# A change to a kernel

A Trainium2 kernel in raw Bass. Each change is traced through the code before it is run; then its result is given, and at the end why.

## The inputs

From the reference program:

~~~python
kernel_name = 'mk_metaformer_d1_conv_nchw512_r4_9ae4a3'
~~~

The reference program's inputs, by name, type and shape:

~~~text
x: float32 [16, 128, 48, 48]
L0_conv_norm_w: float32 [128]
L0_conv_norm_b: float32 [128]
L0_conv_fc1_w: float32 [128, 8]
L0_conv_fc1_b: float32 [8]
L0_conv_fc2_w: float32 [8, 128]
L0_conv_fc2_b: float32 [128]
L0_conv_Win: float32 [4, 32, 64]
L0_conv_conv_w: float32 [4, 32, 1, 3, 3]
L0_conv_conv_b: float32 [4, 32]
L0_conv_Wx: float32 [4, 10, 32]
L0_conv_Wdt: float32 [4, 32, 8]
L0_conv_dt_bias: float32 [4, 32]
L0_conv_A_log: float32 [4, 32, 1]
L0_conv_Dp: float32 [4, 32]
L0_conv_onorm_w: float32 [4, 32]
L0_conv_onorm_b: float32 [4, 32]
L0_conv_Wout: float32 [4, 32, 32]
L0_conv_proj_w: float32 [128, 128]
L0_conv_proj_b: float32 [128]
L0_conv_skip_scale: float32 [1]
L0_ffn_gate_weight: float32 [128, 16]
L0_ffn_w1: float32 [16, 128, 128]
L0_ffn_b1: float32 [16, 128]
L0_ffn_w2: float32 [16, 128, 128]
L0_ffn_b2: float32 [16, 128]
~~~

## The kernel

This version passes the check below. Parts that the changes do not touch are left out, as marked.

~~~python
from contextlib import ExitStack
import concourse.bass as bass
from concourse import mybir
ALU = mybir.AluOpType
ACT = mybir.ActivationFunctionType
AX_X = mybir.AxisListType.X
F32 = mybir.dt.float32
U32 = mybir.dt.uint32
I32 = mybir.dt.int32
F16 = mybir.dt.float16
BF16 = mybir.dt.bfloat16
B, C, HH, WW = 16, 128, 48, 48
L = HH * WW
# ... lines 14 to 18 left out
TH = 3
TL = L // TH
CH = TL // 2
# ... lines 22 to 28 left out
TT = NT // TH
# ... lines 30 to 54 left out
FU = 6
ROUNDS = BITS // 2
SEARCH_OPS = 3 * ROUNDS + 11
MATS = ["J128", "CEN128", "CEN32", "J32", "IDENT", "WZ", "WXT", "WDTT", "WB", "WCC", "WOUT", "PROJ", "FC2"]
VECS = ["norm_w", "norm_b", "conv_b", "dt_bias", "A_log", "Dp", "onorm_w", "onorm_b", "proj_b", "fc1_b", "fc2_b",
        "skip", "eps_in", "eps_ln"]
def wait(eng, semaphore, value):
    if not isinstance(value, int) or value > 0:
        eng.wait_ge(semaphore, value)
# ... lines 64 to 68 left out
def slot(psum, s):
    return psum[:, 2 * s:2 * s + 2, 0:CH]
def third(t):
    return slice(t * TL, (t + 1) * TL)
def halves(ap):
    return ap.rearrange("p (a n) -> p a n", a=2)
def done(b, t=TH - 1):
    return b * TH + (t + 1)
def both(b, t=TH - 1):
    return 2 * done(b, t)
# ... lines 79 to 82 left out
def build_program(nc, x, mats, vecs, fc1, gate, winx, convw, w1, b1, w2, b2, out):
# ... lines 84 to 87 left out
    with ExitStack() as keep:
        psum = keep.enter_context(nc.psum_tensor("psum", [128, 8, 512], F32))
        whole(nc, keep, psum, x, mats, vecs, fc1, gate, winx, convw, w1, b1, w2, b2, rows_dram, acc_dram, zero_dram, slots_dram, out)
class Program:
    n6 = n7 = 0
    def bank6(self):
# ... lines 94 to 98 left out
    def nothing(self, *args):
        pass
    load = conv = u = z = zs = exp_tables = pre = clamp = soft = delta = du = decay = spread_b = spread_c = nothing
    dbu = scan = hc = fc1 = relu1 = fc2 = sex = se = nothing
    yc = sq2 = var2 = rstd2 = yn = g = cen1 = sq1 = var1 = rstd1 = xn = xs = stack = nothing
    mix_out = xm_turned = xm = cen3 = sq3 = var3 = rstd3 = proj = pr = x2 = nothing
    tokens = xt = stats = store_acc = moments = rstd4 = nothing
    lg_scale = lg_shift = lg_exp = normalise = lg_norm = store_rows = nothing
    affinity_turn = affinity_copy = affinity_rows = begin_search = count = ahead = total = decide = nothing
    above = cross = bases = ranks = places = places_turn = digits = nothing
# ... lines 109 to 115 stand in the diff
    eng.cen1(b, par, 1)
    eng.sq1(b, 0)
    eng.var1(b, 0)
    eng.sq1(b, 1)
    eng.rstd1(b, 0)
    eng.xn(b, par, 0)
# ... lines 122 to 125 left out
    eng.xn(b, par, 1)
    eng.var1(b, 2)
    eng.rstd1(b, 2)
    eng.xn(b, par, 2)
    for t in range(TH):
        eng.xs(b, par, t)
    for t in range(TH):
        eng.stack(b, par, t)
def step(eng, s, par, mix=True, last=False, search=True, stream=True, older=True, first=False, fin=True):
# ... lines 135 to 188 left out
    def rest(r):
        if stream if r else older:
            k_rest[r] = eng.bank6()
# ... lines 192 to 195 left out
    def blend(r):
        if stream if r else older:
            k_mix[r] = eng.bank6()
# ... lines 199 to 202 left out
    def scatter_mixed(r):
        if stream if r else older:
            eng.scatter_mixed(s, par, r, k_mix[r])
# ... lines 206 to 214 stand in the diff
            eng.flip(s, n, k_flip[n])
    def flipped(n):
        if fin:
            eng.flipped(s, n, k_flip[n])
    def put(n):
        if fin:
            eng.put(s, n, k_flip[n])
# ... lines 222 to 224 left out
    m.clear(s)
# ... lines 226 to 291 left out
    m.conv(s, 2, 5)
    m.z(s, par, 1, 0)
    m.u(s, 2)
    decide(3)
    q.count(s, 4, ka)
    m.delta(s, 0)
    total(4)
    m.z(s, par, 1, 1)
    q.ahead(s, 4)
    turned(1)
    turn(2)
    decide(4)
    q.count(s, 5, ka)
    q.ahead(s, 5)
    m.zs(s, 1)
    layer1(0)
    before(0)
    turned(2)
    m.z(s, par, 2, 0)
    m.du(s, 0)
    total(5)
    decide(5)
    layer2(2)
    weigh(2)
    m.z(s, par, 2, 1)
    m.zs(s, 2)
# ... lines 318 to 336 left out
    total(7)
    raw(0)
    gather(5)
    scatter(3)
    turn_mixed(1)
    turned_mixed(1)
    m.spread_b(s, 0)
    m.clamp(s, 2)
    m.soft(s, 2)
    q.ahead(s, 7)
    decide(7)
    m.delta(s, 1)
    q.count(s, 8, ka)
    layer1(3)
    before(3)
    turn(4)
    gather(7)
    m.dbu(s, 0)
    m.decay(s, 0)
    layer1(2)
    before(2)
    total(8)
    turned(4)
    layer1(4)
    blend(0)
    m.spread_b(s, 1)
    q.ahead(s, 8)
    decide(8)
    gelu(0, 2)
    m.du(s, 1)
    layer2(4)
    m.scan(s, 0)
    q.count(s, 9, ka)
    summed(0)
    scatter_mixed(0)
    m.spread_c(s, 0)
    weigh(4)
    m.delta(s, 2)
    total(9)
    layer2(5)
    m.spread_b(s, 2)
    fetch(0)
    gather(6)
    k2 = m.bank7()
    m.fc2(s, k2)
    q.ahead(s, 9)
    decide(9)
    before(4)
    tables()
    turn(5)
    weigh(5)
    turned(5)
    scale_mixed(1)
    m.dbu(s, 1)
    m.spread_c(s, 1)
    layer2(6)
    q.count(s, 10, ka)
    total(10)
    m.hc(s, 0)
    m.sex(s, k2)
    weigh(6)
    m.yc(s, 0)
    m.du(s, 2)
    q.normalise(s, 0)
    rest(1)
    q.ahead(s, 10)
    decide(10)
    m.dbu(s, 2)
    m.decay(s, 1)
    m.decay(s, 2)
    m.scan(s, 1)
    raw(1)
    q.affinity_rows(s)
    layer1(5)
    before(5)
    m.sq2(s, 0)
    q.count(s, 11, ka)
    turn(6)
    m.spread_c(s, 2)
    scatter(4)
    turn(7)
    turned(6)
    turned(7)
    m.scan(s, 2)
    layer1(6)
    before(6)
    blend(1)
# ... lines 424 to 430 stand in the diff
    m.hc(s, 2)
    total(11)
    fetch(1)
# ... lines 434 to 438 left out
    fetch(2)
# ... lines 440 to 452 left out
    turned_mixed(2)
    scatter(5)
    m.yn(s, 0)
# ... lines 456 to 462 stand in the diff
    m.sq2(s, 1)
    m.var2(s, 1)
    q.count(s, 14, ka)
    scatter(6)
    m.g(s, 0)
    flipped(1)
    put(1)
# ... lines 470 to 484 left out
    kc = q.bank7()
    q.cross(s, kc)
    m.sq2(s, 2)
    scatter_mixed(1)
    m.var2(s, 2)
    m.yn(s, 1)
    rest(2)
    q.normalise(s, 2)
    raw(2)
    layer1(8)
    f.cen1(nxt, other, 0)
    m.rstd2(s, 2)
    q.bases(s, kc)
    turn(9)
    before(8)
    weigh(8)
    turned(9)
    q.ranks(s)
    turn(10)
    m.g(s, 1)
    q.places(s)
    kp = q.bank7()
    q.places_turn(s, kp)
    f.sq1(nxt, 0)
    turned(10)
    m.yn(s, 2)
    f.var1(nxt, 0)
    f.rstd1(nxt, 0)
    q.digits(s, kp)
    f.cen1(nxt, other, 1)
    f.sq1(nxt, 1)
    m.g(s, 2)
    kh0 = q.bank7()
    q.hot(s, 0, kh0)
    gather(13)
    scatter(8)
    layer2(10)
    f.var1(nxt, 1)
# ... lines 523 to 528 left out
    weigh(10)
    summed(2)
    fetch(3)
# ... lines 532 to 538 stand in the diff
    turned(11)
    f.sq1(nxt, 2)
    q.slots_sum(s, 0, kg0)
# ... lines 542 to 548 stand in the diff
    flipped(2)
    f.var1(nxt, 2)
    f.rstd1(nxt, 2)
    f.xn(nxt, other, 1)
# ... lines 553 to 557 left out
    fetch(4)
    f.xn(nxt, other, 2)
    layer1(11)
    before(11)
    put(2)
# ... lines 563 to 621 left out
    m.pr(s, 0)
# ... lines 623 to 626 left out
    scatter(12)
    layer1(13)
    scatter(13)
# ... lines 630 to 636 stand in the diff
    m.pr(s, 1)
    blend(3)
    m.tokens(s, par, 0)
    m.x2(s, par, 1)
    put(3)
    turn(14)
    flipped(4)
    m.rstd3(s, 2)
    m.proj(s, 2)
    m.pr(s, 2)
# ... lines 647 to 660 left out
    m.stats(s, 1)
    m.xt(s, 2)
    m.stats(s, 2)
# ... lines 664 to 670 stand in the diff
    tables()
    ks = q.bank7()
    q.slots_turn(s, ks)
# ... lines 674 to 680 left out
    put(5)
    km = q.bank6()
    q.rows_mixed(s, km)
    q.match(s, par, km)
def image_steps(eng):
    first_norm(eng, 0, 0)
    step(eng, 0, 0, search=False, stream=False, older=False, fin=False)
    step(eng, 1, 1, stream=False, older=False, fin=False)
    step(eng, 2, 0, older=False, first=True, fin=False)
    for s in range(3, 15):
        step(eng, s, s % 2)
    step(eng, 15, 1, last=True)
    step(eng, 16, 0, mix=False)
    step(eng, 17, 1, mix=False, search=False)
    step(eng, 18, 0, mix=False, search=False, stream=False)
def whole(nc, ctx, psum, x, mats, vecs, fc1, gate, winx, convw, w1, b1, w2, b2, rows_dram, acc_dram, zero_dram, slots_dram, out):
    def sb(name, shape, dt=F32):
        return ctx.enter_context(nc.sbuf_tensor(name, shape, dt))
    m_all = sb("m_all", [128, len(MATS), 128])
    M = {n: m_all[:, i, :] for i, n in enumerate(MATS)}
    v_all = sb("v_all", [128, len(VECS)])
    V = {n: v_all[:, i:i + 1] for i, n in enumerate(VECS)}
# ... lines 703 to 710 left out
    a_neg, fc2_neg, proj_c, a_exp = (vx[:, i:i + 1] for i in range(4))
    X = [sb(f"X{i}", [128, L]) for i in range(2)]
# ... lines 713 to 717 left out
    RS = [sb(f"RS{i}", [128, TL]) for i in range(2)]
    U = sb("U", [128, L])
    ZS = sb("ZS", [128, L])
    CL = sb("CL", [128, L])
    DH = sb("DH", [128, L])
    DU = sb("DU", [128, L])
# ... lines 724 to 781 left out
    FT = [sb(f"FT{i}", [128, 3, C]) for i in range(2)]
    FB = [sb(f"FB{i}", [128, 3, C]) for i in range(2)]
    OT = [sb(f"OT{i}", [128, 3 * 128]) for i in range(2)]
    names = ("consts ints prep_exp prep_vec prep_mm prep_done border_zero b2_parts tables_done bits_made weights "
             "cen1_pe sq1 var1_pe ln1 rstd1 xn xs conv_pe u z_pe zs "
             "pre_pe clamped sp_exp sp_ln delta decay bc_pe du dbu cc_pe h hc se_add se_done "
             "yc_pe sq2 var2_pe ln2 rstd2 yn g out_pe xm_turned xm cen3_pe sq3 var3_pe ln3 rstd3 proj_pe pr x2 "
# ... lines 789 to 795 stand in the diff
        for n, c in (("x_loaded", 2), ("gathered", NG), ("mixed", 2), ("fetched", 2), ("put", 2), ("acc_added", 2),
                     ("stacked", TH)))
    block = ctx.enter_context(nc.Block())
    bank6, bank7 = psum[:, 6, :], psum[:, 7, :]
    at_q, at_r = bank7[:, 478:478 + QD], bank7[:, 494:494 + RD]
    NORM1, NORM2, TAIL = (1, 2, 1), (0, 1, 0), (2, 0, 1)
# ... lines 802 to 806 left out
    def _(sp):
# ... lines 808 to 814 left out
        sp.dma_start(X[0][:], x[0]).then_inc(x_loaded[0], 16)
# ... lines 816 to 818 left out
        for i in range(2):
            sp.dma_start(acc_dram[i][SPARE:SPARE + 128], LR[:]).then_inc(S["spare"], 16)
        sp.dma_start(zero_dram.rearrange("(i p) c -> p i c", p=128), LR[:].unsqueeze(1).to_broadcast([128, NT, C])).then_inc(S["spare"], 16)
        sp.dma_start(w1s[:], w1).then_inc(S["weights"], 16)
        sp.dma_start(w2s[:], w2).then_inc(S["weights"], 16)
        class Sync(Program):
            engine = sp
            def load(self, b, par):
                wait(sp, S["tokens_pe"], (b - 1) * TH)
                sp.sem_inc(S["sp_turn"], 1)
                sp.dma_start(X[par][:], x[b]).then_inc(x_loaded[par], 16)
            def stack(self, b, par, t):
                sp.wait_ge(S["xs"], done(b))
                sp.sem_inc(S["sp_turn"], 1)
# ... lines 833 to 837 left out
            def clear(self, s):
                sp.wait_ge(S["spare"], 48)
                sp.sem_inc(S["sp_turn"], 1)
                sp.dma_start(acc_of[1][s], zero_dram.rearrange("(i p) c -> p i c", p=128)).then_inc(S["cleared"], 16)
            def store_acc(self, s):
                sp.wait_ge(S["xt"], done(s))
                sp.sem_inc(S["sp_turn"], 1)
                sp.dma_start(acc_of[0][s], XT[:, :, 0:C]).then_inc(S["acc_stored"], 16)
            def store_rows(self, s, par):
                wait(sp, S["kept"], (s - 2) * E)
                sp.sem_inc(S["sp_turn"], 1)
                wait(sp, S["normed"], s * TH)
                wait(sp, S["aff_rows"], s)
                sp.dma_start(rows_of[1 - par], XT[:]).then_inc(S["rows_stored"], 16)
            def store_slots(self, s, k):
                sp.wait_ge(S["bank7_clear"], k)
                sp.sem_inc(S["sp_turn"], 1)
                sp.dma_start(slots_dram[s - 1, 0:128 * 2 * EG * RD].rearrange("(p c) -> p c", p=128),
                             IX[:]).then_inc(S["slots_stored"], 16)
                wait(sp, S["slots_stored"], s * 16)
                sp.wait_ge(S["spare"], 48)
                sp.sem_inc(S["sp_turn"], 1)
# ... lines 860 to 870 left out
            def fetch(self, s, n, k):
# ... lines 872 to 876 left out
                sp.sem_inc(S["sp_turn"], 1)
                for part, acc in ((FT, acc_of[0]), (FB, acc_of[1])):
                    sp.dma_start(part[n % 2][:], acc[s - 3, :, 3 * n:3 * n + 3, :]).then_inc(fetched[n % 2], 16)
            def put(self, s, n, k):
                sp.wait_ge(S["bank6_clear"], k)
                sp.sem_inc(S["sp_turn"], 1)
# ... lines 883 to 887 left out
    def _(pool):
# ... lines 889 to 903 left out
        class Gather(Program):
# ... lines 905 to 911 left out
                pool.sem_inc(S["pool_turn"], 1)
# ... lines 913 to 922 left out
            def scatter(self, s, par, j, k):
# ... lines 924 to 926 left out
                wait(pool, S["cleared"] if to else S["acc_stored"], (img + 1) * 16)
                pool.wait_ge(S["bank6_clear"], k)
                wait(pool, acc_added[to], added(img, e))
                pool.sem_inc(S["pool_turn"], 1)
                for c in range(2):
                    col = (e // EG * 2 + c) * EG + e % EG
                    nc.gpsimd.indirect_dma_start(acc_dram[to], bass.IndirectOffsetOnAxis(IDA[of][:, col:col + 1], 0),
                                                 Y[e % NY][:, c, :], None, compute_op=ALU.add).then_inc(acc_added[to], 16)
            def scatter_mixed(self, s, par, r, k):
                img, of, n = (s - 2, par, r - 1) if r else (s - 3, 1 - par, QUADS - 1)
                wait(pool, S["matched"], img + 1)
                pool.wait_ge(S["bank6_clear"], k)
                to = n % 2
                wait(pool, S["cleared"] if to else S["acc_stored"], (img + 1) * 16)
                wait(pool, acc_added[to], added_mixed(img, n))
                pool.sem_inc(S["pool_turn"], 1)
                nc.gpsimd.indirect_dma_start(acc_dram[to], bass.IndirectOffsetOnAxis(IDM[of][:, n:n + 1], 0), YM[r % 2][:],
                                             None, compute_op=ALU.add).then_inc(acc_added[to], 16)
        pool.wait_ge(S["spare"], 48)
# ... lines 946 to 949 left out
    def _(act):
        act.preload_act_table_set("natural_log_exp_and_others")
        act.wait_ge(S["consts"], 16 * 19)
        nc.scalar.activation(a_exp, V["A_log"], ACT.Exp).then_inc(S["prep_exp"], 1)
        act.wait_ge(S["prep_done"], 4)
        act.wait_ge(S["border_zero"], 5)
        class Scalar(Program):
# ... lines 957 to 959 left out
            def rstd(self, ln, ps, b, t, out_sem, eps, scale=1.0):
                nc.scalar.activation(halves(RS[t % 2][:]), slot(psum, ps), ACT.Ln, bias=V[eps],
                                     scale=scale).then_inc(S[ln], 1)
                wait(act, S[ln], done(b, t))
                nc.scalar.activation(RS[t % 2][:], RS[t % 2][:], ACT.Exp, scale=-0.5).then_inc(S[out_sem], 1)
            def square(self, ps, t, out_sem):
                nc.scalar.activation(halves(SQ[t % 2][:]), slot(psum, ps), ACT.Square).then_inc(S[out_sem], 1)
            def u(self, s, t):
                act.wait_ge(S["conv_pe"], done(s, t))
                nc.scalar.activation(halves(U[:, third(t)]), slot(psum, t), ACT.Silu, bias=V["conv_b"]).then_inc(S["u"], 1)
            def zs(self, s, t):
                act.wait_ge(S["z_pe"], done(s, t))
                nc.scalar.activation(halves(ZS[:, third(t)]), slot(psum, t), ACT.Silu).then_inc(S["zs"], 1)
            def soft(self, s, t):
                act.wait_ge(S["clamped"], done(s, t))
                nc.scalar.activation(CL[:, third(t)], CL[:, third(t)], ACT.Exp).then_inc(S["sp_exp"], 1)
                act.wait_ge(S["sp_exp"], done(s, t))
# ... lines 977 to 983 stand in the diff
                                     scale=1.0 / L).then_inc(S["bank7_clear"], 1)
            def sex(self, s, k):
                act.wait_ge(S["bank7_pe"], k)
                nc.scalar.activation(sex[:], bank7[:, 0:1], ACT.Exp, bias=fc2_neg, scale=-1.0).then_inc(S["bank7_clear"], 1)
            def sq2(self, s, t):
                act.wait_ge(S["yc_pe"], done(s, t))
                self.square(NORM2[t], t, "sq2")
# ... lines 991 to 993 left out
            def sq1(self, b, t):
                act.wait_ge(S["cen1_pe"], done(b, t))
                if t == 0:
                    wait(act, S["var2_pe"], b * TH)
                self.square(NORM1[t], t, "sq1")
            def rstd1(self, b, t):
                act.wait_ge(S["var1_pe"], done(b, t))
                self.rstd("ln1", 0, b, t, "rstd1", "eps_in", 1.0 + 1e-5)
            def xs(self, b, par, t):
                act.wait_ge(S["xn"], both(b))
# ... lines 1004 to 1011 left out
            def rstd3(self, s, t):
                act.wait_ge(S["var3_pe"], done(s, t))
                if t == 2:
                    act.wait_ge(S["pr"], done(s, 0))
                self.rstd("ln3", TAIL[t], s, t, "rstd3", "eps_ln")
            def xt(self, s, t):
                act.wait_ge(S["tokens_pe"], done(s, t))
                wait(act, S["rows_stored"], s * 16)
                nc.scalar.activation(XT[:, TT * t:TT * t + TT, :].rearrange("p (a i) c -> p a (i c)", a=2),
                                     psum[:, 2 * TAIL[t]:2 * TAIL[t] + 2, 0:3 * RW], ACT.Copy).then_inc(S["xt"], 1)
            def rstd4(self, s):
                wait(act, S["moments"], s * 5 + 5)
                nc.scalar.activation(mom[:, 4], mom[:, 3], ACT.Ln, bias=V["eps_ln"], scale=1.0 / C).then_inc(S["r4_ln"], 1)
                wait(act, S["r4_ln"], s + 1)
                nc.scalar.activation(mom[:, 4], mom[:, 4], ACT.Exp, scale=-0.5).then_inc(S["rstd4"], 1)
            def lg_exp(self, s):
                wait(act, S["shifted"], s * 4)
                nc.scalar.activation(LG[:], LG[:], ACT.Exp).then_inc(S["lg_exp"], 1)
# ... lines 1030 to 1074 left out
            def normalise(self, s, t):
# ... lines 1076 to 1078 left out
                for i in range(TT * t, TT * t + TT):
                    last = nc.scalar.activation(XT[:, i, 0:C], XT[:, i, 0:C], ACT.Identity, bias=mom[:, 5, i:i + 1],
                                                scale=mom[:, 4, i:i + 1])
                last.then_inc(S["normed"], 1)
            def flipped(self, s, n, k):
# ... lines 1084 to 1088 left out
    def _(dve):
# ... lines 1090 to 1092 left out
        for dx in range(3):
            v.tensor_tensor(wconv[:, :, dx, :], winxs, convws[:, :, dx, :], ALU.mult).then_inc(S["prep_vec"], 1)
        v.tensor_scalar(skipped[:], M["CEN32"], V["Dp"], None, ALU.mult).then_inc(S["prep_vec"], 1)
        v.tensor_scalar(projw, M["PROJ"], V["norm_w"], None, ALU.mult).then_inc(S["prep_vec"], 1)
        v.tensor_scalar(fc2_neg, V["fc2_b"], -1.0, None, ALU.mult).then_inc(S["prep_vec"], 1)
        dve.wait_ge(S["prep_exp"], 1)
        v.tensor_scalar(a_neg, a_exp, -1.0, None, ALU.mult).then_inc(S["prep_vec"], 1)
        dve.wait_ge(S["prep_mm"], 4)
        v.tensor_copy(wdelta[:], psum[:, 0, 0:128]).then_inc(S["prep_done"], 1)
        v.tensor_copy(projc[:], psum[:, 2, 0:128]).then_inc(S["prep_done"], 1)
        v.tensor_tensor(proj_c, psum[:, 4, 0:1], V["proj_b"], ALU.add).then_inc(S["prep_done"], 1)
        v.tensor_copy(gatec[:], psum[:, 6, 0:E]).then_inc(S["prep_done"], 1)
# ... lines 1105 to 1112 left out
        v.tensor_tensor(before_it[:], sums[:], less, ALU.mult).then_inc(nd, 1)
# ... lines 1114 to 1120 left out
        v.tensor_scalar(own[:, 1:2], place, float(SPARE - 1), None, ALU.add).then_inc(nd, 1)
        for r in range(ROUNDS + 1):
            v.tensor_scalar(bits[:, r], fours, float(2 ** (BITS - 2 - 2 * r)) if r < ROUNDS else 0.0,
                            float(shifted_eight(r - 1)) if r else 0.0, ALU.mult, ALU.add).then_inc(S["bits_made"], 1)
# ... lines 1125 to 1145 left out
        def ps_rows(ps):
            return slot(psum, ps).rearrange("p a (h w) -> p a h w", w=WW)
        class Vector(Program):
            engine = dve
            def clamp(self, s, t):
                dve.wait_ge(S["pre_pe"], done(s, t))
                v.tensor_scalar(halves(CL[:, third(t)]), slot(psum, t), V["dt_bias"], SOFTPLUS_MAX,
# ... lines 1153 to 1179 stand in the diff
                dve.wait_ge(S["bank7_clear"], k)
                v.tensor_scalar(s1[:, 0:1], sex[:], 1.0, None, ALU.add).then_inc(S["se_add"], 1)
                wait(dve, S["se_add"], s * 2 + 1)
                v.reciprocal(s1[:, 1:2], s1[:, 0:1]).then_inc(S["se_add"], 1)
                wait(dve, S["se_add"], s * 2 + 2)
# ... lines 1185 to 1196 stand in the diff
                v.scalar_tensor_tensor(turned_interior(par, t).rearrange("p (a h) w -> p a h w", a=2), ps_rows(NORM1[t])[64:128],
                                       V["norm_w"][64:128], rows(RS[t % 2][64:128, :]), ALU.mult, ALU.mult).then_inc(S["xn"], 1)
                v.scalar_tensor_tensor(interior(par, t)[0:64].rearrange("p (a h) w -> p a h w", a=2), ps_rows(NORM1[t])[0:64],
                                       V["norm_w"][0:64], rows(RS[t % 2][0:64, :]), ALU.mult, ALU.mult).then_inc(S["xn"], 1)
            def xm_turned(self, s, par, t):
                dve.wait_ge(S["out_pe"], done(s, t))
                wait(dve, S["se_done"], s + 1)
                back = U[64:128].rearrange("p (h w) -> p w h", w=WW)[:, 16 * t:16 * t + 16, :]
                v.scalar_tensor_tensor(back.rearrange("p (a w) h -> p a w h", a=2),
                                       interior(par, t)[64:128].rearrange("p (a h) w -> p a h w", a=2),
                                       s1[64:128, 2:3], ps_rows(TAIL[t])[64:128], ALU.mult, ALU.mult).then_inc(S["xm_turned"], 1)
            def xm(self, s, par, t):
                dve.wait_ge(S["out_pe"], done(s, t))
                wait(dve, S["se_done"], s + 1)
                v.scalar_tensor_tensor(rows(U[0:64, third(t)]),
                                       interior(par, t)[0:64].rearrange("p (a h) w -> p a h w", a=2),
                                       s1[0:64, 2:3], ps_rows(TAIL[t])[0:64], ALU.mult, ALU.mult).then_inc(S["xm"], 1)
# ... lines 1214 to 1223 stand in the diff
                for i in range(TT * t, TT * t + TT):
                    last = v.bn_stats(ST[:, i, :], XT[:, i, 0:C])
                last.then_inc(S["stats"], 1)
            def moments(self, s):
# ... lines 1228 to 1230 left out
                v.tensor_tensor(mom[:, 0], st[:, 1], st[:, 4], ALU.add).then_inc(sem, 1)
                v.tensor_tensor(mom[:, 1], st[:, 1], st[:, 4], ALU.subtract).then_inc(sem, 1)
                v.tensor_tensor(mom[:, 2], st[:, 2], st[:, 5], ALU.add).then_inc(sem, 1)
                wait(dve, sem, s * 5 + 2)
                v.tensor_tensor(mom[:, 1], mom[:, 1], mom[:, 1], ALU.mult).then_inc(sem, 1)
                wait(dve, sem, s * 5 + 4)
                v.scalar_tensor_tensor(mom[:, 3], mom[:, 1], C / 4.0, mom[:, 2], ALU.mult, ALU.add).then_inc(sem, 1)
            def lg_scale(self, s):
                wait(dve, S["rstd4"], s)
                v.tensor_tensor(LG[:], XT[:, :, C:RW].rearrange("p (i g) e -> p g i e", g=SG),
                                mom[:, 4].rearrange("p (i g) -> p g i", g=SG).unsqueeze(3).to_broadcast([128, SG, SR, E]),
                                ALU.mult).then_inc(S["shifted"], 1)
            def lg_shift(self, s):
                v.scalar_tensor_tensor(mom[:, 5], mom[:, 0], -0.5, mom[:, 4], ALU.mult, ALU.mult).then_inc(S["shifted"], 1)
# ... lines 1245 to 1249 left out
            def lg_norm(self, s):
                wait(dve, S["lg_exp"], s)
                v.tensor_reduce(lgst[:, 1], LG[:], AX_X, ALU.add).then_inc(S["lg_sum"], 1)
# ... lines 1253 to 1255 left out
                v.tensor_tensor(LG[:], LG[:], lgst[:, 1].unsqueeze(3).to_broadcast([128, SG, SR, E]),
                                ALU.mult).then_inc(S["aff"], 1)
# ... lines 1258 to 1300 left out
            def places(self, s):
                n = 3 * ROUNDS + 6
                wait(dve, S["searched"], self.step_of(s, n))
                v.tensor_tensor(P1, P1, GT1, ALU.mult).then_inc(S["searched"], 1)
                v.tensor_tensor(P2, P2, EQ1, ALU.mult).then_inc(S["searched"], 1)
                wait(dve, S["searched"], self.step_of(s, n + 2))
                v.tensor_tensor(P1, P1, P2, ALU.add).then_inc(S["searched"], 1)
            def digits(self, s, k):
                n = 3 * ROUNDS + 9
                dve.wait_ge(S["bank7_pe"], k)
                v.tensor_scalar(si[:].rearrange("p g i e -> p (g i e)"), bank7[:, 0:SG * SP_], -1.0, None,
                                ALU.add).then_inc(S["bank7_clear"], 1)
# ... lines 1313 to 1327 left out
            def slots_sum(self, s, g, k):
                dve.wait_ge(S["bank7_pe"], k)
                if g == 0:
                    wait(dve, S["slots_stored"], (s - 1) * 16)
                    v.tensor_copy(IX[:], bank7[:, 0:2 * EG * RD]).then_inc(S["bank7_clear"], 1)
                else:
                    v.tensor_tensor(IX[:], bank7[:, 0:2 * EG * RD], IX[:], ALU.add).then_inc(S["bank7_clear"], 1)
            def columns(self, s, par, k):
# ... lines 1336 to 1341 left out
                v.tensor_scalar(IDA[1 - par][:], bank7[:, 0:2 * E], base[:], None, ALU.add).then_inc(S["bank7_clear"], 1)
                dve.wait_ge(S["bank7_clear"], k)
                v.tensor_scalar(base[:], base[:], float(L), None, ALU.add).then_inc(S["indexed"], 1)
            def match(self, s, par, k):
                of, sem = 1 - par, S["at_match"]
                dve.wait_ge(S["bank6_pe"], k)
                wait(dve, S["indexed"], s)
                v.tensor_tensor(EQ[of][:], bank6.rearrange("p (n c) -> p n c", n=QUADS),
                                MT[:].unsqueeze(2).to_broadcast([128, QUADS, 128]), ALU.is_equal).then_inc(S["bank6_clear"], 1)
                dve.wait_ge(S["bank6_clear"], k)
                v.tensor_tensor(scratch, EQ[of][:], later[:].unsqueeze(1).to_broadcast([128, QUADS, 128]),
                                ALU.mult).then_inc(sem, 1)
# ... lines 1354 to 1356 left out
                v.tensor_scalar(FM[:], FM[:], own[:, 0:1], own[:, 1:2], ALU.is_gt, ALU.mult).then_inc(sem, 1)
                wait(dve, sem, (s - 1) * 3 + 3)
                v.tensor_tensor(IDM[of][:], FM[:], MA[:], ALU.max).then_inc(S["matched"], 1)
            def weigh(self, s, j, k):
                img = s - 2 if j >= 4 else s - 3
                e = (j - 4) % E
                dve.wait_ge(S["bank6_pe"], k)
                wait(dve, acc_added[e % 2], landed(img, e - NY))
# ... lines 1365 to 1373 stand in the diff
        mm = nc.tensor.matmul
        def full(ps, weights, src, at=0):
            for a in range(2):
                last = mm(psum[:, 2 * ps + a, 0:CH], weights, src[:, at + a * CH:at + (a + 1) * CH], start=True, stop=True)
# ... lines 1378 to 1380 left out
        mm(psum[:, 0, 0:128], M["WXT"][0:32], M["WDTT"][0:32], start=True, stop=True).then_inc(S["prep_mm"], 1)
        mm(psum[:, 2, 0:128], M["CEN128"], projw, start=True, stop=True).then_inc(S["prep_mm"], 1)
        mm(psum[:, 4, 0:1], M["PROJ"], V["norm_b"], start=True, stop=True).then_inc(S["prep_mm"], 1)
        mm(psum[:, 6, 0:E], M["CEN128"], gates[:], start=True, stop=True).then_inc(S["prep_mm"], 1)
# ... lines 1385 to 1389 left out
        class Tensor(Program):
            engine = pe
            def conv(self, s, t, part):
                a, dx = divmod(part, 3)
                if part == 0:
                    wait(pe, stacked[t], (s + 1) * (3 * KD * 16))
                    wait(pe, S["xt"], s * TH + (-1, 0, -2)[t])
# ... lines 1397 to 1400 left out
                if part == 5:
                    last.then_inc(S["conv_pe"], 1)
            def z(self, s, par, t, a):
                pe.wait_ge(S["u"], done(s, t))
                for k in range(KD):
                    img = XS[par][:].rearrange("p (h w) -> p h w", w=PW)[:, 1:1 + HH, 1:1 + WW]
                    last = mm(psum[32 * k:32 * k + 32, 2 * t + a, 0:CH], M["WZ"][:, 32 * k:32 * k + 32],
# ... lines 1408 to 1410 left out
            def pre(self, s, t):
                pe.wait_ge(S["zs"], done(s, t))
                full(t, wdelta[:], U, t * TL).then_inc(S["pre_pe"], 1)
            def fc1(self, s, par, k):
                wait(pe, S["bank7_clear"], k - 1)
                pe.wait_ge(S["xs"], done(s))
                for n in range(TH):
                    last = mm(bank7[0:R1, 0:1], fc1s[:], zsum[par][:, n:n + 1], start=(n == 0), stop=(n == TH - 1))
                last.then_inc(S["bank7_pe"], 1)
            def fc2(self, s, k):
# ... lines 1421 to 1436 stand in the diff
                    last = mm(to, skipped[:], U[:, cols], start=False, stop=True)
                last.then_inc(S["yc_pe"], 1)
            def var2(self, s, t):
# ... lines 1440 to 1442 left out
                else:
                    wait(pe, S["ln2"], done(s, t - 1))
                full(2, M["J32"], SQ[t % 2]).then_inc(S["var2_pe"], 1)
# ... lines 1446 to 1452 stand in the diff
                    pe.wait_ge(S["xn"], both(b, 0))
                full(NORM1[t], M["CEN128"], X[par], t * TL).then_inc(S["cen1_pe"], 1)
# ... lines 1455 to 1461 stand in the diff
            def mix_out(self, s, t, last_image):
                pe.wait_ge(S["g"], done(s))
# ... lines 1464 to 1472 stand in the diff
                        last = mm(psum[32 * k:32 * k + 32, 2 * TAIL[t] + a, 0:CH], M["WOUT"][:, 32 * k:32 * k + 32],
                                  in_order(k, seq, 2 * t + a), start=True, stop=True)
                last.then_inc(S["out_pe"], 1)
            def cen3(self, s, t):
                pe.wait_ge(S["xm_turned"], done(s))
                pe.wait_ge(S["xm"], done(s, t))
                full(TAIL[t], M["CEN128"], U, t * TL).then_inc(S["cen3_pe"], 1)
            def var3(self, s, t):
                pe.wait_ge(S["sq3"], done(s, t))
                full(TAIL[t], M["J128"], SQ[t % 2]).then_inc(S["var3_pe"], 1)
            def proj(self, s, t):
                pe.wait_ge(S["ln3"], done(s, t))
                full(TAIL[t], projc[:], U, t * TL).then_inc(S["proj_pe"], 1)
            def tokens(self, s, par, t):
                pe.wait_ge(S["x2"], done(s, t))
                for i in range(TT):
                    at = (TT * t + i) * 128
                    tile = psum[:, 2 * TAIL[t] + i // 3, i % 3 * RW:i % 3 * RW + RW]
                    nc.tensor.transpose(tile[:, 0:C], X[par][:, at:at + 128], M["IDENT"])
# ... lines 1492 to 1497 left out
                    last = nc.tensor.transpose(bank7[0:SP_, g * 128:g * 128 + 128], LG[:, g].rearrange("p i e -> p (i e)"), M["IDENT"])
                last.then_inc(S["bank7_pe"], 1)
            def total(self, s, n, k):
                wait(pe, S["bank7_clear"], k - 1)
                wait(pe, S["searched"], (s - 1) * SEARCH_OPS + (3 * n + 2))
                mm(bank7[0:SP_, 0:11], sums[:], cnt[:], start=True, stop=True).then_inc(S["bank7_pe"], 1)
            def cross(self, s, k):
# ... lines 1505 to 1507 left out
                mm(bank7[0:SP_, 2:4], sums[:], cc[:], start=True, stop=True).then_inc(S["bank7_pe"], 1)
# ... lines 1509 to 1524 left out
            def slots_turn(self, s, k):
                wait(pe, S["bank7_clear"], k - 1)
                wait(pe, S["slots_loaded"], s * 128)
                nc.tensor.transpose(bank7[:, 0:128], LR[:], M["IDENT"]).then_inc(S["bank7_pe"], 1)
            def rows_mixed(self, s, k):
                wait(pe, S["bank6_clear"], k - 1)
                wait(pe, S["slots_loaded"], s * 128)
# ... lines 1532 to 1545 left out
            def blend(self, s, r, k, raw):
# ... lines 1547 to 1549 left out
                wait(pe, S["scaled"], img * QUADS + n + 1)
                mm(bank6[:, 0:C], EG4[:], YR[:], start=True, stop=True).then_inc(S["bank6_pe"], 1)
            def turn_mixed(self, s, n, k):
                wait(pe, S["bank6_clear"], k - 1)
                wait(pe, mixed[n % 2], (s - 2) * 32 + (n // 2 + 1) * 16)
                nc.tensor.transpose(bank6[:, 0:4 * SHORT], GM[n % 2][:, 0:C], M["IDENT"]).then_inc(S["bank6_pe"], 1)
            def turn(self, s, j, k):
                wait(pe, S["bank6_clear"], k - 1)
                wait(pe, gathered[j % NG], (s - 2) * (E // NG * 32) + (j // NG + 1) * 32)
                for c in range(2):
                    last = nc.tensor.transpose(bank6[:, c * FULL:(c + 1) * FULL], G[j % NG][:, c, 0:C], M["IDENT"])
                last.then_inc(S["bank6_pe"], 1)
            def layer1(self, s, j, k, turned):
                wait(pe, S["bank7_clear"], k - 1)
                pe.wait_ge(S["bank6_clear"], turned)
                mm(bank7[:, 0:CAP], w1s[:, j, :], PH[:, j % NH, :], start=True, stop=True).then_inc(S["bank7_pe"], 1)
            def layer2(self, s, j, k):
# ... lines 1567 to 1569 left out
                mm(bank6[:, 0:2 * C], pick[:, e:e + 1].to_broadcast([80, FULL]),
                   b2p[:].unsqueeze(1).to_broadcast([80, 2, C]), start=True, stop=False)
                for c in range(2):
                    last = mm(bank6[:, c * C:(c + 1) * C], PH[:, e % NH, c * FULL:(c + 1) * FULL], w2s[:, e, :],
                              start=False, stop=(c == 1))
# ... lines 1575 to 1583 stand in the diff
    import numpy as np
    import concourse.bacc as bacc
    from concourse.bass_utils import run_bass_kernel_spmd as run
# ... lines 1587 to 1596 left out
    m["IDENT"] = np.eye(128, dtype=f32)
    m["J128"] = np.full((128, 128), 1.0 / C, f32)
    m["J32"] = blocks(lambda k: f32(1.0 / DC))
    m["CEN128"] = m["IDENT"] - m["J128"]
    m["CEN32"] = m["IDENT"] - m["J32"]
# ... lines 1602 to 1638 left out
    args = [nc.dram_tensor("in_" + n, a.shape, mybir.dt.from_np(a.dtype), kind="ExternalInput").ap()
# ... lines 1640 to 1644 left out
~~~

## The check

Each version is built for the chip and then run in the instruction-level simulator with its race detector on. The run must end, and the outputs must be finite and agree with the reference within bounds. A version can fail by a data race, a semaphore race, a deadlock, NaN or inf, wrong values, a read of memory that it has not written, or a refusal by the build. The simulator fills memory that was never written with NaN and refuses most reads of bytes that still belong to an earlier tile.

## Change 1, to the kernel above

~~~diff
--- before.py
+++ after.py
@@ -109,7 +109,7 @@
     hot = hot_scale = slots_pe = slots_sum = store_slots = slots_turn = columns = nothing
     rows_mixed = match = scale_mixed = rest = raw = blend = summed = scatter_mixed = nothing
     gather = turn_mixed = turned_mixed = turn = turned = layer1 = before = gelu = layer2 = weigh = scatter = nothing
-    fetch = join = flip = flipped = put = clear = nothing
+    fetch = flip = flipped = put = clear = nothing
 IDLE = Program()
 def first_norm(eng, b, par):
     eng.cen1(b, par, 0)
@@ -206,9 +206,6 @@
     def fetch(n):
         if fin:
             eng.fetch(s, n, k_flip[n - 2])
-    def join(n):
-        if fin:
-            eng.join(s, n)
     def flip(n):
         if fin:
             k_flip[n] = eng.bank6()
@@ -424,7 +421,6 @@
     summed(1)
     layer1(7)
     before(7)
-    join(0)
     flip(0)
     flipped(0)
     m.hc(s, 1)
@@ -456,7 +452,6 @@
     total(13)
     q.ahead(s, 13)
     decide(13)
-    join(1)
     flip(1)
     gather(10)
     turn(8)
@@ -532,7 +527,6 @@
     turn(11)
     f.xn(nxt, other, 0)
     f.cen1(nxt, other, 2)
-    join(3)
     flip(3)
     gather(12)
     f.rstd1(nxt, 1)
@@ -542,7 +536,6 @@
     flipped(3)
     layer1(10)
     before(10)
-    join(2)
     flip(2)
     put(0)
     fetch(5)
@@ -630,7 +623,6 @@
     scatter(14)
     scatter(15)
     m.x2(s, par, 0)
-    join(4)
     flip(4)
     m.rstd3(s, 1)
     m.proj(s, 1)
@@ -664,7 +656,6 @@
     layer1(15)
     before(15)
     put(4)
-    join(5)
     flip(5)
     flipped(5)
     gelu(3, 15)
@@ -789,7 +780,7 @@
              "tokens_pe xt stats moments r4_ln rstd4 shifted lg_exp normed lg_sum lg_rec aff aff_rows "
              "searched hot_scaled indexed kept gelu "
              "bank6_pe bank6_clear bank7_pe bank7_clear "
-             "matched at_match scaled spare pool_turn sp_turn acc_stored cleared joined rows_stored slots_stored slots_loaded").split()
+             "matched at_match scaled spare pool_turn sp_turn acc_stored cleared rows_stored slots_stored slots_loaded").split()
     S = {n: ctx.enter_context(nc.semaphore("m_" + n)) for n in names}
     x_loaded, gathered, mixed, fetched, put_done, acc_added, stacked = (
         [ctx.enter_context(nc.semaphore(f"m_{n}{i}")) for i in range(c)]
@@ -977,7 +968,7 @@
                 nc.scalar.activation(CL[:, third(t)], CL[:, third(t)], ACT.Ln, bias=1.0).then_inc(S["sp_ln"], 1)
             def decay(self, s, t):
                 act.wait_ge(S["delta"], done(s, t))
-                nc.scalar.activation(CL[:, third(t)], DH[:, third(t)], ACT.Exp, scale=a_neg).then_inc(S["decay"], 1)
+                nc.scalar.activation(halves(CL[:, third(t)]), slot(psum, t), ACT.Exp, scale=a_neg).then_inc(S["decay"], 1)
             def relu1(self, s, k):
                 act.wait_ge(S["bank7_pe"], k)
                 nc.scalar.activation(se1[:], bank7[0:R1, 0:1], ACT.Relu, bias=V["fc1_b"][0:R1],
@@ -1153,27 +1144,28 @@
                                 ALU.add, ALU.min).then_inc(S["clamped"], 1)
             def delta(self, s, t):
                 dve.wait_ge(S["sp_ln"], done(s, t))
-                dve.wait_ge(S["conv_pe"], done(s))
-                v.scalar_tensor_tensor(halves(DH[:, third(t)]), slot(psum, t), V["dt_bias"],
+                v.scalar_tensor_tensor(slot(psum, t), slot(psum, t), V["dt_bias"],
                                        halves(CL[:, third(t)]), ALU.add, ALU.max).then_inc(S["delta"], 1)
             def du(self, s, t):
                 dve.wait_ge(S["delta"], done(s, t))
-                v.tensor_tensor(DU[:, third(t)], DH[:, third(t)], U[:, third(t)], ALU.mult).then_inc(S["du"], 1)
+                dve.wait_ge(S["conv_pe"], done(s))
+                v.tensor_tensor(halves(DU[:, third(t)]), slot(psum, t), halves(U[:, third(t)]), ALU.mult).then_inc(S["du"], 1)
             def dbu(self, s, t):
                 dve.wait_ge(S["bc_pe"], done(s, t))
                 dve.wait_ge(S["du"], done(s, t))
-                v.tensor_tensor(halves(DU[:, third(t)]), halves(DU[:, third(t)]), slot(psum, t),
-                                ALU.mult).then_inc(S["dbu"], 1)
+                v.tensor_tensor(slot(psum, t), halves(DU[:, third(t)]), slot(psum, t), ALU.mult).then_inc(S["dbu"], 1)
             def scan(self, s, t):
                 dve.wait_ge(S["decay"], done(s, t))
                 dve.wait_ge(S["dbu"], done(s, t))
-                if t:
-                    wait(dve, S["h"], done(s, t - 1))
-                v.tensor_tensor_scan(DH[:, third(t)], CL[:, third(t)], DU[:, third(t)],
-                                     DH[:, t * TL - 1:t * TL] if t else 0.0, ALU.mult, ALU.add).then_inc(S["h"], 1)
+                for a in range(2):
+                    at = t * TL + a * CH
+                    if at:
+                        wait(dve, S["h"], both(s, t) - 2 + a)
+                    v.tensor_tensor_scan(DH[:, at:at + CH], CL[:, at:at + CH], psum[:, 2 * t + a, 0:CH],
+                                         DH[:, at - 1:at] if at else 0.0, ALU.mult, ALU.add).then_inc(S["h"], 1)
             def hc(self, s, t):
                 dve.wait_ge(S["cc_pe"], done(s, t))
-                dve.wait_ge(S["h"], done(s, t))
+                dve.wait_ge(S["h"], both(s, t))
                 v.tensor_tensor(halves(DU[:, third(t)]), halves(DH[:, third(t)]), slot(psum, t),
                                 ALU.mult).then_inc(S["hc"], 1)
             def se(self, s, k):
@@ -1185,12 +1177,12 @@
                 v.tensor_tensor(s1[:, 2:3], s1[:, 1:2], V["skip"], ALU.mult).then_inc(S["se_done"], 1)
             def yn(self, s, t):
                 dve.wait_ge(S["rstd2"], done(s, t))
-                v.scalar_tensor_tensor(halves(CL[:, third(t)]), slot(psum, NORM2[t]), V["onorm_w"], halves(RS[t % 2][:]),
+                v.scalar_tensor_tensor(slot(psum, NORM2[t]), slot(psum, NORM2[t]), V["onorm_w"], halves(RS[t % 2][:]),
                                        ALU.mult, ALU.mult).then_inc(S["yn"], 1)
             def g(self, s, t):
                 dve.wait_ge(S["yn"], done(s, t))
                 dve.wait_ge(S["zs"], done(s, t))
-                v.scalar_tensor_tensor(CL[:, third(t)], CL[:, third(t)], V["onorm_b"], ZS[:, third(t)],
+                v.scalar_tensor_tensor(halves(CL[:, third(t)]), slot(psum, NORM2[t]), V["onorm_b"], halves(ZS[:, third(t)]),
                                        ALU.add, ALU.mult).then_inc(S["g"], 1)
             def xn(self, b, par, t):
                 dve.wait_ge(S["rstd1"], done(b, t))
@@ -1214,10 +1206,10 @@
             def pr(self, s, t):
                 dve.wait_ge(S["proj_pe"], done(s, t))
                 dve.wait_ge(S["rstd3"], done(s, t))
-                v.tensor_tensor(halves(CL[:, third(t)]), slot(psum, TAIL[t]), halves(RS[t % 2][:]), ALU.mult).then_inc(S["pr"], 1)
+                v.tensor_tensor(slot(psum, TAIL[t]), slot(psum, TAIL[t]), halves(RS[t % 2][:]), ALU.mult).then_inc(S["pr"], 1)
             def x2(self, s, par, t):
                 dve.wait_ge(S["pr"], done(s, t))
-                v.scalar_tensor_tensor(X[par][:, third(t)], CL[:, third(t)], proj_c, X[par][:, third(t)],
+                v.scalar_tensor_tensor(halves(X[par][:, third(t)]), slot(psum, TAIL[t]), proj_c, halves(X[par][:, third(t)]),
                                        ALU.add, ALU.add).then_inc(S["x2"], 1)
             def stats(self, s, t):
                 dve.wait_ge(S["xt"], done(s, t))
@@ -1365,9 +1357,6 @@
                 v.tensor_tensor(Y[e % NY][:], bank6[:, 0:2 * C].rearrange("p (c n) -> p c n", c=2),
                                 GT[:, e % NH, :].unsqueeze(2).to_broadcast([FULL, 2, C]),
                                 ALU.mult).then_inc(S["bank6_clear"], 1)
-            def join(self, s, n):
-                wait(dve, fetched[n % 2], (s - 3) * 96 + (n // 2 + 1) * 32)
-                v.tensor_tensor(FT[n % 2][:], FT[n % 2][:], FB[n % 2][:], ALU.add).then_inc(S["joined"], 1)
         image_steps(Vector())
     @block.tensor
     def _(pe):
@@ -1421,16 +1410,17 @@
                 wait(pe, S["bank7_clear"], k - 1)
                 mm(bank7[:, 0:1], M["FC2"][0:R1], se1[:], start=True, stop=True).then_inc(S["bank7_pe"], 1)
             def spread_b(self, s, t):
-                pe.wait_ge(S["delta"], done(s, t))
+                pe.wait_ge(S["du"], done(s, t))
+                pe.wait_ge(S["decay"], done(s, t))
                 full(t, M["WB"], U, t * TL).then_inc(S["bc_pe"], 1)
             def spread_c(self, s, t):
-                pe.wait_ge(S["dbu"], done(s, t))
+                pe.wait_ge(S["h"], both(s, t))
                 full(t, M["WCC"], U, t * TL).then_inc(S["cc_pe"], 1)
             def yc(self, s, t):
                 pe.wait_ge(S["hc"], done(s, t))
                 pe.wait_ge(S["u"], done(s, t))
                 if t == 2:
-                    pe.wait_ge(S["yn"], done(s, 0))
+                    pe.wait_ge(S["g"], done(s, 0))
                 for a in range(2):
                     cols, to = slice(t * TL + a * CH, t * TL + (a + 1) * CH), psum[:, 2 * NORM2[t] + a, 0:CH]
                     mm(to, M["CEN32"], DU[:, cols], start=True, stop=False)
@@ -1446,7 +1436,7 @@
             def cen1(self, b, par, t):
                 if t == 0:
                     wait(pe, x_loaded[par], (b + (2 - par)) * 8)
-                    wait(pe, S["yn"], b * TH - 1)
+                    wait(pe, S["g"], b * TH - 1)
                 elif t == 1:
                     wait(pe, S["ln2"], b * TH)
                 else:
@@ -1455,7 +1445,7 @@
             def var1(self, b, t):
                 pe.wait_ge(S["sq1"], done(b, t))
                 if t == 0:
-                    wait(pe, S["yn"], b * TH)
+                    wait(pe, S["g"], b * TH)
                 else:
                     wait(pe, S["ln1"], done(b, t - 1))
                 full(0, M["J128"], SQ[t % 2]).then_inc(S["var1_pe"], 1)
@@ -1464,9 +1454,9 @@
                 if t == 0:
                     wait(pe, *((S["ln2"], done(s)) if last_image else (S["xn"], both(s + 1, 1))))
                 elif t == 1:
-                    wait(pe, *((S["yn"], done(s)) if last_image else (S["ln1"], done(s + 1))))
+                    wait(pe, *((S["g"], done(s)) if last_image else (S["ln1"], done(s + 1))))
                 else:
-                    wait(pe, *((S["yn"], done(s)) if last_image else (S["xn"], both(s + 1))))
+                    wait(pe, *((S["g"], done(s)) if last_image else (S["xn"], both(s + 1))))
                 seq = CL[:].rearrange("p (h w) -> p h w", w=WW)
                 for a in range(2):
                     for k in range(KD):
@@ -1575,9 +1565,11 @@
                 last.then_inc(S["bank6_pe"], 1)
             def flip(self, s, n, k):
                 wait(pe, S["bank6_clear"], k - 1)
-                wait(pe, S["joined"], (s - 3) * FU + n + 1)
+                wait(pe, fetched[n % 2], (s - 3) * 96 + (n // 2 + 1) * 32)
                 for c in range(3):
-                    last = nc.tensor.transpose(bank6[:, c * 128:c * 128 + 128], FT[n % 2][:, c, :], M["IDENT"])
+                    tile = bank6[:, c * 128:c * 128 + 128]
+                    mm(tile, FT[n % 2][:, c, :], M["IDENT"], start=True, stop=False)
+                    last = mm(tile, FB[n % 2][:, c, :], M["IDENT"], start=False, stop=True)
                 last.then_inc(S["bank6_pe"], 1)
         image_steps(Tensor())
 def kernel(**inputs):
~~~

### Trace

1. Hunks in order.
- `join` disappears from `Program`, from `step` (the helper and six calls) and from the semaphore names ("joined").
- `decay` reads `slot(psum, t)` (banks 2t and 2t+1) instead of `DH`, and still writes `CL`.
- `delta` writes slot t in place and loses its `conv_pe` wait. `du` reads slot t and gains that wait. `dbu` writes slot t.
- `scan` becomes two half scans, reading the PSUM halves and incrementing `h` twice. `hc` waits for `both(s, t)`.
- `yn`/`g` and `pr`/`x2` pass their intermediate value through PSUM instead of `CL`.
- Vector's `join` method goes.
- `spread_b` waits for `du` and `decay` instead of `delta`. `spread_c` waits for `h` at `both(s, t)` instead of `dbu`.
- `yc`, `cen1`, `var1` and `mix_out` wait for `g` where they waited for `yn`.
- `flip` waits on `fetched` and sums FT and FB with two accumulating matmuls into bank 6.
- No call of `spread_b`, `decay`, `du`, `spread_c` or `scan` moves within `step`.

2. Operand rules. `scalar_tensor_tensor(slot(psum, t), slot(psum, t), V["dt_bias"], halves(CL...))` has one PSUM tensor input and an F32 output, so it keeps to the limit of one PSUM input per VectorE instruction. `du`, `dbu`, `yn`, `g`, `pr` and `x2` have the same form. The scan takes its decay from `CL` (SBUF), its addend from `psum[:, 2 * t + a, 0:CH]` and its initial value from `DH[:, at-1:at]`. CH = 2304/3/2 = 384 words, which is 1536 bytes inside a 2048-byte bank. Nothing here is illegal.

3. The removed `conv_pe` wait. Could an early write of `DH` or `DU` overtake a reader in `conv`? `delta` no longer touches `DH`. The first `DU` write is `du`, which now has `dve.wait_ge(S["conv_pe"], done(s))`, and `scan` writes `DH` only after `dbu`, which follows `du`. The wait has moved along with the protected write.

4. Counts of `h`. For s=0, t=0: a=0 has no wait and makes h=1; a=1 waits for both(0,0)-2+1 = 1 and makes h=2. For t=1: a=0 waits for 4-2 = 2, a=1 for 3, ending at 4. For t=2 the waits are 4 and 5, ending at 6. At s=1, t=0 the first half has no predecessor and a=1 waits for 8-2+1 = 7, met after the first increment. `hc` at (0,0) waits for 2. The chained initial column is guarded each time.

5. Do `decay` and `du` read the same banks together? Both wait only on `delta`. The Trainium skill's PSUM page counts a ScalarE read against a VectorE read of one bank and quadrant as a collision. For t=0, `m.du(s, 0)` precedes `m.clamp(s, 2)` on VectorE, and ScalarE does `soft(s, 2)`, which waits for `clamped` at done(s,2), before `decay(s, 0)`. VectorE is a strict FIFO, so this pair is kept apart. For t=1 and t=2 the stream positions matter, so the order of `step` is needed next.

6. The new `spread_b` wait, t=0, s=0. TensorE needs du=1 and decay=1. ScalarE reaches `decay(0,0)` after `soft(0,2)`, which needs `clamp(0,2)` and therefore `pre(0,2)`. The call of `pre` is in left-out lines; nothing printed places it after `spread_b(0)`. This one is left open.

7. `spread_b`, t=1, s=0. The printed call order is:
- `m.spread_b(s, 1)`
- `m.du(s, 1)`, `m.scan(s, 0)`, `m.spread_c(s, 0)`, `m.delta(s, 2)`, `m.spread_b(s, 2)`
- `k2 = m.bank7()`, `m.fc2(s, k2)`
- `m.dbu(s, 1)`, `m.spread_c(s, 1)`
- `m.hc(s, 0)`, `m.sex(s, k2)`, `m.yc(s, 0)`, `m.du(s, 2)`
- `m.dbu(s, 2)`, `m.decay(s, 1)`, `m.decay(s, 2)`.

TensorE at `spread_b(0,1)` executes `pe.wait_ge(S["decay"], done(s, t))` with done(0,1)=2. The only printed increment of `decay` is in Scalar's `decay`; call (0,0) gives 1, so (0,1) must run to give 2.

8. Can ScalarE reach `decay(0,1)`? Its stream has `sex(0, k2)` first, with `act.wait_ge(S["bank7_pe"], k)`. The number k2 is taken just before `fc2`, and the matching increment is `mm(bank7[:, 0:1], M["FC2"][0:R1], se1[:], ...).then_inc(S["bank7_pe"], 1)` on TensorE. That instruction stands after `spread_b(0,1)` in TensorE's stream.

Could another increment lift `bank7_pe` to k2? Bank 7 users number themselves in call order and at s=0 increment once each on TensorE, so the k2-th increment is `fc2`'s own. TensorE is held at a wait ahead of it; its reorder window pulls LDWEIGHTS forward only, and matmuls stay in program order. The count stays below k2.

9. The cycle: TensorE `spread_b(0,1)` waits for ScalarE `decay(0,1)`; ScalarE is held earlier at `sex(0,k2)`; `sex` waits for TensorE `fc2`, which is behind `spread_b(0,1)`. Before the change `spread_b` waited for `delta` alone, which VectorE issued earlier, so no cycle stood there. Are these calls active at s=0? `step(eng, 0, 0, search=False, stream=False, older=False, fin=False)` leaves mix=True, and these calls use the `m` that carries the mixer. The line binding `m` is left out, but some step must run the mixer, and the cycle is there in each one.

10. Other orders of the same kind. `spread_b(s,2)` now needs `du(s,2)`, which VectorE issues after `weigh(6)`; that needs `layer2(6)`, behind `spread_b(s,2)` on TensorE when the stream is on. `spread_c(s,1)` needs `scan(s,1)`, issued after `decide(10)`, while `total(10)` is behind `spread_c(s,1)` on TensorE. The new waits do not suit the old order in several places.

11. Bank 6 in `flip`: each c opens with `start=True, stop=False` and closes with `start=False, stop=True` before the next c starts. A later clear of written bits harms no finished sum. The fetched count, (s-3)*96 + (n//2+1)*32, covers both FT and FB: for s=3, n=0 it is 32, two DMAs of 16. The sum is sound, and `fin` is off in step 0 anyway.

12. The `g` waits. `g` now reads slot NORM2[t], so `yc(2)` waits for `g(s,0)` before reusing slot 0. `cen1(b,0)` waits for 3b-1, which covers slot 1's reader `g(b-1,1)`; `var1` waits for 3b, covering slot 0. These match the longer life of the slots.

13. Weighing. The t=1 and t=2 PSUM reads are only a possible collision, and they lie behind the point where the engines stop. The cycle of step 9 holds on every schedule, in the first mixer step, before any output. The forecast is a deadlock: TensorE at `spread_b(0,1)` and ScalarE at `sex` at the latest, each waiting for the other.

Verdict before the run: it deadlocks (chance of passing: 3 in 100).

### Result

The version deadlocked.

~~~text
DeadlockException: Deadlock detected!
simulate(): machine quiescent with 33 timeline(s) still parked — deadlock:
  core 0 I-126: parked on SemWait { wait: SyncWait { sync_type: semaphore, id: 117, ant_name: Some("m_xs"), wait_mode: sem_ge_imm, wait_value: Some(6), wait_reg: None }, receive_overhead_ns: 0 }
  core 0 I-13138: parked on SemWait { wait: SyncWait { sync_type: semaphore, id: 128, ant_name: Some("m_bc_pe"), wait_mode: sem_ge_imm, wait_value: Some(2), wait_reg: None }, receive_overhead_ns: 11 }
  core 0 I-1918: parked on SemWait { wait: SyncWait { sync_type: semaphore, id: 169, ant_name: Some("m_indexed"), wait_mode: sem_ge_imm, wait_value: Some(1), wait_reg: None }, receive_overhead_ns: 8 }
  core 0 I-20209: parked on SemWait { wait: SyncWait { sync_type: semaphore, id: 127, ant_name: Some("m_decay"), wait_mode: sem_ge_imm, wait_value: Some(2), wait_reg: None }, receive_overhead_ns: 29 }
  core 0 I-7799: parked on SemWait { wait: SyncWait { sync_type: semaphore, id: 174, ant_name: Some("m_bank7_pe"), wait_mode: sem_ge_imm, wait_value: Some(2), wait_reg: None }, receive_overhead_ns: 8 }
[cut]
~~~

## Trying a fix

Steps 7 to 9 found it: `m_decay` 2 is TensorE at `spread_b(0,1)`, `m_bank7_pe` 2 is ScalarE at `sex`; `m_bc_pe` 2 is VectorE's `dbu(0,1)`. The list is cut. A repair must call each slot's readers before its overwriter, at step 10's places and around `g` too.

~~~diff
--- before.py
+++ after.py
@@ -338,4 +338,5 @@
     turn_mixed(1)
     turned_mixed(1)
+    m.decay(s, 0)
     m.spread_b(s, 0)
     m.clamp(s, 2)
@@ -344,4 +345,6 @@
     decide(7)
     m.delta(s, 1)
+    m.du(s, 1)
+    m.decay(s, 1)
     q.count(s, 8, ka)
     layer1(3)
@@ -350,5 +353,4 @@
     gather(7)
     m.dbu(s, 0)
-    m.decay(s, 0)
     layer1(2)
     before(2)
@@ -361,5 +363,4 @@
     decide(8)
     gelu(0, 2)
-    m.du(s, 1)
     layer2(4)
     m.scan(s, 0)
@@ -370,7 +371,7 @@
     weigh(4)
     m.delta(s, 2)
+    m.du(s, 2)
     total(9)
     layer2(5)
-    m.spread_b(s, 2)
     fetch(0)
     gather(6)
@@ -381,4 +382,6 @@
     before(4)
     tables()
+    m.decay(s, 2)
+    m.spread_b(s, 2)
     turn(5)
     weigh(5)
@@ -386,4 +389,5 @@
     scale_mixed(1)
     m.dbu(s, 1)
+    m.scan(s, 1)
     m.spread_c(s, 1)
     layer2(6)
@@ -394,5 +398,4 @@
     weigh(6)
     m.yc(s, 0)
-    m.du(s, 2)
     q.normalise(s, 0)
     rest(1)
@@ -400,7 +403,4 @@
     decide(10)
     m.dbu(s, 2)
-    m.decay(s, 1)
-    m.decay(s, 2)
-    m.scan(s, 1)
     raw(1)
     q.affinity_rows(s)
@@ -410,5 +410,4 @@
     q.count(s, 11, ka)
     turn(6)
-    m.spread_c(s, 2)
     scatter(4)
     turn(7)
@@ -416,4 +415,5 @@
     turned(7)
     m.scan(s, 2)
+    m.spread_c(s, 2)
     layer1(6)
     before(6)
@@ -450,4 +450,5 @@
     scatter(5)
     m.yn(s, 0)
+    m.g(s, 0)
     total(13)
     q.ahead(s, 13)
@@ -460,5 +461,4 @@
     q.count(s, 14, ka)
     scatter(6)
-    m.g(s, 0)
     flipped(1)
     put(1)
@@ -484,4 +484,5 @@
     m.var2(s, 2)
     m.yn(s, 1)
+    m.g(s, 1)
     rest(2)
     q.normalise(s, 2)
@@ -497,5 +498,4 @@
     q.ranks(s)
     turn(10)
-    m.g(s, 1)
     q.places(s)
     kp = q.bank7()
@@ -504,4 +504,5 @@
     turned(10)
     m.yn(s, 2)
+    m.g(s, 2)
     f.var1(nxt, 0)
     f.rstd1(nxt, 0)
@@ -509,5 +510,4 @@
     f.cen1(nxt, other, 1)
     f.sq1(nxt, 1)
-    m.g(s, 2)
     kh0 = q.bank7()
     q.hot(s, 0, kh0)
@@ -968,5 +968,5 @@
                 nc.scalar.activation(CL[:, third(t)], CL[:, third(t)], ACT.Ln, bias=1.0).then_inc(S["sp_ln"], 1)
             def decay(self, s, t):
-                act.wait_ge(S["delta"], done(s, t))
+                act.wait_ge(S["du"], done(s, t))
                 nc.scalar.activation(halves(CL[:, third(t)]), slot(psum, t), ACT.Exp, scale=a_neg).then_inc(S["decay"], 1)
             def relu1(self, s, k):
~~~

Each third now runs `delta`, `du`, `decay`, `spread_b`, `dbu`, `scan`, `spread_c`, `hc` in call order, and each `g` follows its `yn`, ahead of `cen1` and `var1`. `decay` waits for `du`, so the two reads of one bank no longer meet. Semaphore counts and bank numbers stay as they were. The remaining risk lies in left-out calls and in `fetch`, whose guard for FB without `join` is not printed. A pass is likely. Chance of passing: 77 in 100.

The patched version passed the check.

The pass confirms the reordered calls and the waits as a whole, though not on a chip. The patch cures the fault and keeps the PSUM hand-over. `decay` now waits for `du` of its third, which makes the `du` wait in `spread_b` redundant. Calling every reader before its overwriter is more than a repair must do: `spread_b(0, 0)` stood before `decay(0, 0)`, and the failing run got past it. A reader must only not sit behind a wait for TensorE's later work. Nor is each `g` ahead of `cen1`: `m.g(s, 2)` stands after `f.cen1(nxt, other, 0)`, which needs only `g(s, 1)`, and ahead of `f.var1(nxt, 0)`. No run tested the `g` moves or the new `decay` wait alone. Reading `m_bank7_pe` 2 as `sex` guessed at the left-out `bank7`.

## Why change 1 failed

The rule comes from the code: an engine's stream must not wait for an increment that lies behind a wait on its own later instruction. Before the change `spread_b` waited only for `delta`, since `decay` and `du` read `DH`, not the bank. A chip would hang too: the Trainium skill's page on debugging hangs names an unsatisfiable set of semaphore waits as a cause.

The trace in hindsight. The forecast of a deadlock was right, by the right cause: steps 7 to 9 decided it. Step 8 rested on the left-out `bank7`, step 9 on the left-out binding of `m`, and step 10's cycles on the left-out bodies of other calls. Step 6's doubt is settled: a TensorE wait for `decay` 2 lies past `spread_b(0, 0)`.

Step 10's further order faults were not run alone. In the patched version `spread_b(s, 2)` stands after `du(s, 2)`, and `spread_c(s, 1)` after `scan(s, 1)`. Step 5's open pair is gone too, since `decay` waits for `du`. Step 5 was wrong that both wait only on `delta`, as `du` also waits for `conv_pe`. Step 13 put the t=1 reads behind the stop, but `du(0, 1)` stands before `dbu(0, 1)`, where VectorE was parked; only `decay(0, 1)` lay behind. Step 12 looked at the counts of the `g` waits but not at call order: `f.cen1(nxt, other, 0)` stood before `m.g(s, 1)`. Whether that would have closed a second cycle rests on left-out lines; the patched version calls each `g` right after its `yn`.

To carry over. When a change makes an engine wait for instructions of other engines, as an in-place PSUM rewrite does for a matmul and the readers of its bank, list each engine's calls in order. Follow every wait that stands ahead of the awaited instructions, through further engines too, and check that none needs an increment that comes after the new wait in its own engine's stream.
